# A change to a kernel

A Trainium2 kernel in raw Bass. Each change is traced through the code before it is run; then its result is given, and at the end why.

## The inputs

From the reference program:

~~~python
kernel_name = 'mk_vit_tower_d1_tok_img1024_r4_eba820'
~~~

The reference program's inputs, by name, type and shape:

~~~text
x: float32 [16, 3, 96, 96]
L0_tok_W: float32 [256, 768]
L0_tok_b: float32 [256]
L0_attn_proj_w: float32 [2, 256, 1024]
L0_attn_proj_b: float32 [2, 1024]
L0_attn_reto_w: float32 [2, 256, 256]
L0_attn_reto_b: float32 [2, 256]
L0_attn_ln1_g: float32 [2, 256]
L0_attn_ln1_b: float32 [2, 256]
L0_attn_ln2_g: float32 [2, 256]
L0_attn_ln2_b: float32 [2, 256]
L0_attn_ffn1_w: float32 [2, 256, 1024]
L0_attn_ffn1_b: float32 [2, 1024]
L0_attn_ffn2_w: float32 [2, 1024, 256]
L0_attn_ffn2_b: float32 [2, 256]
L0_attn_lnf_g: float32 [256]
L0_attn_lnf_b: float32 [256]
L0_ffn_clip_x: float32 [1]
L0_ffn_clip_down: float32 [1]
L0_ffn_w_gate: float32 [704, 256]
L0_ffn_w_up: float32 [704, 256]
L0_ffn_w_down: float32 [256, 704]
~~~

## The kernel

This version passes the check below. Parts that the changes do not touch are left out, as marked.

~~~python
from contextlib import ExitStack
import concourse.bass as bass
import numpy as np
from concourse import mybir
F32 = mybir.dt.float32
F16 = mybir.dt.float16
BF16 = mybir.dt.bfloat16
I32 = mybir.dt.int32
ALU = mybir.AluOpType
ACT = mybir.ActivationFunctionType
AX = mybir.AxisListType
P = 128
IMAGES, SEQ = 16, 36
TOKENS = IMAGES * SEQ
DIM = 256
DT = DIM // P
PATCH = 768
PT = PATCH // P
LAYERS = 2
HEADS = 16
HEAD_DIM = DIM // HEADS
FFN = 1024
FT = FFN // P
INNER = 704
IT = (INNER + P - 1) // P
TAIL = INNER - (IT - 1) * P
HALVES = 2
HALF = TOKENS // HALVES
GROUP_IMAGES = (3, 3, 2)
GROUP = 3 * SEQ
GROUP_TOKENS = [n * SEQ for n in GROUP_IMAGES]
GROUPS = len(GROUP_IMAGES)
QUADS = 4
PAIRS = HEADS // 2
SLOTS = HEADS // QUADS
QMAX = 127.0
ROUND = 1.5 * 2.0**23
EPS = 1e-5
TOK_PARTS = 3
TOK_PART = PT // TOK_PARTS
RING = 6
GELU_RING = 4
LANES = 96
BLOCKS = HALF // LANES
ADDENDS = [f"{n}_b{l}" for l in range(LAYERS) for n in ("reto", "ffn2")] + ["lnf_b"]
SPLIT_NORM_COLUMNS = [f"{n}{LAYERS - 1}" for n in ("ln1_g", "ln2_g", "ln1_b", "ln2_b")]
COLUMNS = [(n, DT) for n in ADDENDS + SPLIT_NORM_COLUMNS] + [(f"ffn1_b{l}", FT) for l in range(LAYERS)]
COLUMNS += [("tok_b", DT), ("pos", DT), ("lnf_g", DT), ("even", 1), ("odd", 1),
            ("eps", 1), ("eps_squared", 1), ("clip_x", 1), ("clip_down", 1)]
COLUMNS += [(f"{n}_b{l}", DT) for l in range(LAYERS) for n in ("q", "k", "xo")]
COLUMNS += [(f"{n}{l}", DT) for l in range(LAYERS - 1) for n in ("ln1_g", "ln1_b", "ln2_g", "ln2_b")]
COLUMN_AT = {}
_at = 0
for _n, _w in COLUMNS:
    COLUMN_AT[_n] = _at
    _at += _w
N_COLUMNS = _at
LN_OUTER, LN_FINAL, LN_QUANT = 0, 2 * LAYERS + 1, 2 * LAYERS + 2
SPLIT_LAYER = LAYERS - 1
LN_SPLIT = (2 * SPLIT_LAYER + 1, 2 * SPLIT_LAYER + 2)
SPLIT_WEIGHTS = [("proj", SPLIT_LAYER), ("ffn1", SPLIT_LAYER), ("ffn2", SPLIT_LAYER)]
CHUNKS = 8
CHUNK = DT * 4 * DIM // CHUNKS
BOUND = {w: i for i, w in enumerate(SPLIT_WEIGHTS)}
NORM_BOUNDS, GELU_BOUND, BOUNDS = 3, 5, 6
GAIN_MAXIMA, SHIFT_MAXIMA, FFN_MAXIMUM, MAXIMA = 3, 5, 7, 8
EXPONENT_BITS = 0x7F800000
EXPONENT_ONE = 1 << 23
SCALE_STEPS = 12
def layer_steps(l, before_last):
    ln1, ln2, after = 2 * l + 1, 2 * l + 2, 2 * l + 3
    a, b = range(HALVES)
    ln1_var = [("var", ln1, b)] if l else []
    outer_spread = [] if l else [("spread", LN_OUTER, b), ("lift", b)]
    gather, share = ([], []) if l == SPLIT_LAYER else ([("gather",)], [("share",)])
    final_mean = [("mean", LN_FINAL, a)] if after == LN_FINAL else []
    after_norm = [("square", LN_QUANT, a)] if after == LN_FINAL else [("affine", after, a)]
    return [
        ("q", l, a, 1), ("k", l, a, 1), ("v", l, a, 0), *ln1_var, ("scores", l, a, 0, 0),
        ("v", l, a, 1), ("scores", l, a, 0, 1), ("spread", ln1, b), ("affine", ln1, b), *outer_spread, ("v", l, a, 2),
        ("scores", l, a, 1, 0), ("xo", l, a, 0), ("retain", l, a, 0), ("scores", l, a, 1, 1), ("xo", l, a, 1),
        ("scores", l, a, 2, 0), ("q", l, b, 0), ("retain", l, a, 1), ("scores", l, a, 2, 1), ("k", l, b, 0),
        ("q", l, b, 1), ("retain", l, a, 2), ("k", l, b, 1), ("gate", l, a),
        ("scores", l, b, 0, 0), ("v", l, b, 0), ("reto", l, a, 0), ("scores", l, b, 0, 1), ("reto", l, a, 1),
        ("square", ln2, a), ("v", l, b, 1), ("scores", l, b, 1, 0), ("xo", l, b, 0), ("var", ln2, a),
        ("retain", l, b, 0), ("scores", l, b, 1, 1), ("v", l, b, 2), ("spread", ln2, a), ("affine", ln2, a),
        ("xo", l, b, 1), ("scores", l, b, 2, 0), ("ffn1", l, a, 0), ("retain", l, b, 1), ("scores", l, b, 2, 1),
        ("ffn1", l, a, 1), *gather, ("ffn1", l, a, 2), ("retain", l, b, 2), *share, ("ffn1", l, a, 3), ("gate", l, b),
        ("ffn1", l, a, 4), ("reto", l, b, 0), ("reto", l, b, 1), ("square", ln2, b), ("ffn1", l, a, 5),
        ("ffn1", l, a, 6), ("ffn1", l, a, 7), ("var", ln2, b),
        ("ffn2", l, a, 0), ("spread", ln2, b), ("affine", ln2, b), ("ffn2", l, a, 1), ("square", after, a),
        ("ffn1", l, b, 0), ("ffn1", l, b, 1), ("ffn1", l, b, 2), ("var", after, a), *final_mean,
        ("ffn1", l, b, 3), ("ffn1", l, b, 4), ("spread", after, a), *after_norm,
        ("ffn1", l, b, 5), ("ffn1", l, b, 6), ("ffn1", l, b, 7), *before_last,
    ]
def build_schedule():
    a, b = range(HALVES)
    steps = [("tok", c, m, part) for c, m, part in ((a, 0, 0), (a, 0, 1), (a, 1, 0), (a, 1, 1), (b, 0, 0))]
    steps += [("mean", LN_OUTER, a), ("square", LN_OUTER, a), ("tok", b, 0, 1), ("tok", b, 1, 0),
              ("var", LN_OUTER, a), ("tok", b, 1, 1), ("spread", 1, a), ("affine", 1, a), ("spread", LN_OUTER, a),
              ("mean", LN_OUTER, b), ("square", LN_OUTER, b), ("centre",), ("lift", a),
              ("q", 0, a, 0), ("k", 0, a, 0), ("var", LN_OUTER, b)]
    for l in range(LAYERS - 1):
        steps += layer_steps(l, [("q", l + 1, a, 0), ("k", l + 1, a, 0)])
        steps += [("ffn2", l, b, 0), ("ffn2", l, b, 1), ("square", 2 * l + 3, b)]
    l = LAYERS - 1
    steps += layer_steps(l, [("turn", 0), ("turn", 1)])
    steps += [("var", LN_QUANT, a), ("ffn2", l, b, 0), ("turn", 2), ("turn", 3), ("turn", 4), ("turn", 5),
              ("spread", LN_QUANT, a), ("ffn2", l, b, 1), ("square", LN_FINAL, b), ("var", LN_FINAL, b),
              ("mean", LN_FINAL, b), ("spread", LN_FINAL, b), ("square", LN_QUANT, b), ("var", LN_QUANT, b),
              ("spread", LN_QUANT, b)]
    steps += [("max", 0), ("fit", 0)]
    for c in range(HALVES):
        for j in range(IT):
            steps += [("swi", c, j), ("up", c, j)]
            if (c, j) == (0, 1):
                steps += [("fit", 1)]
    steps += [("max", 1)]
    steps += [("down", c, m) for c in range(HALVES) for m in range(DT)]
    return steps
SCHEDULE = build_schedule()
MEASURE_AT = {("v", 0, 0, 2): SPLIT_WEIGHTS[0], ("xo", 0, 0, 1): SPLIT_WEIGHTS[1], ("v", 0, 1, 1): SPLIT_WEIGHTS[2]}
CENTRE_AT = [("q", 0, 0, 0), ("affine", 2, 0)]
_steps = [("ffn1", 0, 0, 3 + n) for n in range(4)] + [("ffn2", 0, 0, 0)] * 4
_steps += [("ffn2", 0, 1, 0)] * 4 + [("ffn2", 0, 1, 1)] * 4 + [s for s in SCHEDULE if s[:2] == ("scores", 1)][:CHUNKS]
SPLIT_AT = {}
for _i, _s in enumerate(_steps):
    SPLIT_AT.setdefault(_s, []).append(_i)
QUANT_MEASURE_AT = {("v", 1, 0, 2): 0, ("xo", 1, 0, 1): 1, ("v", 1, 1, 1): 2}
_steps = SCHEDULE[SCHEDULE.index(("xo", 1, 1, 0)):]
INNER_AT = {s: (i % 2, i // 2) for i, s in enumerate(_steps[:2 * IT])}
DOWN_AT = {s: t for t, s in enumerate(_steps[2 * IT:2 * IT + DT])}
FFN1_SPLIT = [s[1:] for s in SCHEDULE if s[:2] == ("ffn1", SPLIT_LAYER)]
FILLS = {"max": 2, "retain": 0, "gate": 0, "affine": 0, "square": 0, "lift": 0, "fit": 0}
def drains(step):
    return 2 if step[0] in ("k", "v") or step[:2] in (("var", LN_OUTER), ("spread", LN_FINAL)) or step == ("turn", 5) else 1
def plan_ring():
    where, used, drained, at = {}, [0] * RING, [0] * RING, 0
    for step in SCHEDULE:
        fills = FILLS.get(step[0], 1)
        if step[0] == "scores":
            step, fills = step[:-1], QUADS if step[-1] == 0 else 0
        elif step[0] == "tok":
            step, fills = step[:-1], 1 if step[-1] == 0 else 0
        for n in range(fills):
            bank = at % RING
            at += 1
            used[bank] += 1
            where[step, n] = (bank, used[bank], drained[bank], drained[bank] + drains(step))
            drained[bank] += drains(step)
    return where
def tower_program(nc: bass.Bass, x_t, tok_w, columns, v_bias, decay, proj_w, reto_w, ffn1_w, ffn2_w,
                  w_gate, w_up, w_down, identity, out):
    ring = plan_ring()
    with ExitStack() as ctx:
        def sb(name, shape, dt=F32):
            return ctx.enter_context(nc.sbuf_tensor(name, shape, dt))
        def sem(name):
            return ctx.enter_context(nc.semaphore(name))
        bank = [ctx.enter_context(nc.psum_tensor(f"bank{i}", [P, 512], F32)) for i in range(RING)]
        retained = [ctx.enter_context(nc.psum_tensor(f"retained{t}", [P, 512], F32)) for t in range(DT)]
        patches = sb("patches", [P, HALVES, PT, HALF])
        tok_ws = sb("tok_ws", [P, PT, DIM])
        cols = sb("cols", [P, N_COLUMNS])
        v_bias_s = sb("v_bias_s", [P, LAYERS, DIM])
        decay_s = sb("decay_s", [GROUP, QUADS, SLOTS, GROUP])
        proj_s = sb("proj_s", [P, LAYERS, DT, 4 * DIM])
        reto_s = sb("reto_s", [P, LAYERS, DT, DIM])
        ffn1_s = sb("ffn1_s", [P, LAYERS, DT, FFN])
        ffn2_s = sb("ffn2_s", [P, LAYERS, FT, DIM])
        gate_up_s = sb("gate_up_s", [P, 2, IT, DIM])
        down_s = sb("down_s", [P, DT, INNER])
        ident = sb("ident", [P, P])
        ident16 = sb("ident16", [P, P], BF16)
        flat_weights = {("proj", 1): proj_s[:, 1].rearrange("p t m -> p (t m)")}
        for l in range(LAYERS):
            flat_weights["ffn1", l] = ffn1_s[:, l].rearrange("p t m -> p (t m)")
            flat_weights["ffn2", l] = ffn2_s[:, l].rearrange("p t m -> p (t m)")
        flat_patches = patches[:].rearrange("p c t n -> p (c t n)")
        places = [flat_patches[:, 0:CHUNKS * CHUNK]] + [flat_weights[w] for w in SPLIT_WEIGHTS[:-1]]
        flat_pairs = {w: place.bitcast(F16).rearrange("p (s n) -> p s n", s=2)
                      for w, place in zip(SPLIT_WEIGHTS, places)}
        weight_pairs = {w: pair.rearrange("p s (t m) -> p s t m", t=FT if w[0] == "ffn2" else DT)
                        for w, pair in flat_pairs.items()}
        gelu_ring = (flat_patches[:, CHUNKS * CHUNK:CHUNKS * CHUNK + GELU_RING * HALF]
                     .rearrange("p (i n) -> p i n", i=GELU_RING))
        maxima = sb("maxima", [P, MAXIMA])
        top_diagonal = sb("top_diagonal", [MAXIMA, MAXIMA])
        row_tops = sb("row_tops", [MAXIMA, 1])
        tops = sb("tops", [P, MAXIMA])
        bounds = sb("bounds", [P, BOUNDS])
        partial_bound = sb("partial_bound", [P, 1])
        exponents = sb("exponents", [P, BOUNDS])
        scales = sb("scales", [P, BOUNDS])
        inverses = sb("inverses", [P, BOUNDS])
        unscale = sb("unscale", [P, len(SPLIT_WEIGHTS)])
        split_norm = sb("split_norm", [P, 2, len(LN_SPLIT), DT])
        k_scale = sb("k_scale", [P, 2])
        k_odd_bias = sb("k_odd_bias", [P, LAYERS, DT])
        averager = sb("averager", [P, P])
        ones = sb("ones", [LANES, P])
        tok_bias = sb("tok_bias", [P, DT])
        addend_bias = sb("addend_bias", [P, len(ADDENDS), DT])
        addend_mean = sb("addend_mean", [P, LAYERS, DT + FT])
        k_even_bias = sb("k_even_bias", [P, LAYERS, DT])
        hidden = sb("hidden", [P, HALVES, DT, HALF])
        stream = sb("stream", [P, HALVES, DT, HALF])
        centred = sb("centred", [P, HALVES, DT, HALF])
        deviation = sb("deviation", [LANES, HALVES, 2, BLOCKS])
        table_call = sb("table_call", [LANES, BLOCKS])
        rstd = sb("rstd", [LANES, HALVES, 2, BLOCKS])
        gelu_s = sb("gelu_s", [P, HALVES, FT, HALF])
        rstd_diagonal = sb("rstd_diagonal", [LANES, HALVES, BLOCKS, LANES])
        normed = sb("normed", [P, HALVES, DT, HALF])
        outer_diagonal = gelu_s[0:LANES, :, 0].rearrange("p c (b n) -> p c b n", b=BLOCKS)
        squares = normed
        z = sb("z", [P, HALVES, DT, HALF])
        z_pairs = sb("z_pairs", [P, HALVES, 2, DT, HALF], F16)
        q_s = sb("q_s", [P, HALVES, DT, HALF])
        k_even = sb("k_even", [P, HALVES, DT, HALF])
        k_odd = sb("k_odd", [P, HALVES, DT, HALF])
        silu_xo = sb("silu_xo", [P, HALVES, DT, HALF])
        v_s = sb("v_s", [P, HALVES, GROUPS, PAIRS, 64])
        probs = sb("probs", [GROUP, 2, QUADS, SLOTS, GROUP])
        gated = z
        row_max = sb("row_max", [P, 2, IT])
        down_max = sb("down_max", [P, DT])
        w_scale = sb("w_scale", [P, 2, IT])
        w_inv = sb("w_inv", [P, 2, IT])
        down_scale = sb("down_scale", [P, DT])
        down_inv = sb("down_inv", [P, DT])
        gate_up_q = sb("gate_up_q", [P, 2, IT, DIM], BF16)
        down_q = sb("down_q", [P, DT, INNER], BF16)
        gate_up_t = (tok_ws[:].rearrange("p t m -> p (t m)").bitcast(BF16)[:, 0:2 * DT * INNER]
                     .rearrange("p (n t i) -> p n t i", n=2, t=DT))
        down_t = sb("down_t", [P, IT, DIM], BF16)
        clip_scale = sb("clip_scale", [P, 2])
        part_max = sb("part_max", [P, 2, HALVES * IT])
        lane_max = sb("lane_max", [P, 2])
        whole_max = sb("whole_max", [1, 2])
        act_scale = sb("act_scale", [P, 2])
        act_inv = sb("act_inv", [P, 2])
        gate_up_scale = sb("gate_up_scale", [P, 2, IT])
        out_scale = sb("out_scale", [P, DT])
        x_q = sb("x_q", [P, HALVES, DT, HALF], BF16)
        silu_g = silu_xo[:, :, 1]
        gelu_pairs = (gelu_s[:].rearrange("p c j n -> p (c j n)").bitcast(F16)
                      .rearrange("p (c j s n) -> p c j s n", c=HALVES, j=FT, s=2))
        h_mid = gelu_s[:, :, 0:IT]
        h_q = (v_s[:].rearrange("p c g h n -> p (c g h n)").bitcast(BF16)[:, 0:HALVES * IT * HALF]
               .rearrange("p (c j n) -> p c j n", c=HALVES, j=IT))
        out_s = centred
        final_centred, final_product, final_result = q_s, k_even, k_odd
        final_spread = silu_xo[:, :, 0]
        filled = [sem(f"filled{i}") for i in range(RING)]
        drained = [sem(f"drained{i}") for i in range(RING)]
        loads = {n: sem(f"load_{n}") for n in
                 (["cols", "tok_w_rest", "v_bias", "decay", "ident", "gate", "up", "down_w"]
                  + [f"{w}{p}" for p in range(TOK_PARTS) for w in ("tok_w", "x0_", "x1_")]
                  + [f"{w}{l}" for l in range(LAYERS) for w in ("proj", "reto", "ffn1", "ffn2")])}
        def per_half(name):
            return [sem(f"{name}{c}") for c in range(HALVES)]
        constants_made = sem("constants_made")
        ident16_made = sem("ident16_made")
        tok_bias_made = sem("tok_bias_made")
        k_bias_made = sem("k_bias_made")
        v_zeroed = sem("v_zeroed")
        maxima_measured = sem("maxima_measured")
        tops_spread = sem("tops_spread")
        scales_made = sem("scales_made")
        weights_scaled = sem("weights_scaled")
        high_made = sem("high_made")
        weights_split = sem("weights_split")
        z_made = per_half("z_made")
        z_split = per_half("z_split")
        stream_biased = per_half("stream_biased")
        gelu_high = sem("gelu_high")
        gelu_split = sem("gelu_split")
        stats_zeroed = sem("stats_zeroed")
        addends_summed = sem("addends_summed")
        addends_scaled = sem("addends_scaled")
        addends_centred = [sem(f"addends_centred{l}") for l in range(LAYERS)]
# ... lines 283 to 317 left out
        def col(name, t=0, n=1):
            return cols[:, COLUMN_AT[name] + t:COLUMN_AT[name] + t + n]
        def wait_filled(eng, step, n=0):
            b, use, _, _ = ring[step, n]
            eng.wait_ge(filled[b], use)
            return b
        def wait_drained(eng, step, n=0):
            b, _, _, after = ring[step, n]
            eng.wait_ge(drained[b], after)
        def wait_norm_input(eng, n, c):
            if n == LN_OUTER:
                for m in range(DT):
                    wait_drained(eng, ("tok", c, m))
            else:
                eng.wait_ge(final_scaled[c], DT)
        def norm_source(n):
            return centred if n in (LN_OUTER, 1, LN_QUANT) else stream
        def norm_result(n):
            return stream if n == LN_OUTER else normed
        def split_chunk(i):
            w, at = SPLIT_WEIGHTS[i // CHUNKS], slice(i % CHUNKS * CHUNK, (i % CHUNKS + 1) * CHUNK)
            return w, flat_weights[w][:, at], flat_pairs[w][:, :, at]
        def unscaled(kind, l):
            if (kind, l) not in SPLIT_WEIGHTS:
                return 1.0
            i = BOUND[kind, l]
            return unscale[:, i:i + 1]
        def group_columns(g):
            return slice(g * GROUP, g * GROUP + GROUP_TOKENS[g])
        def over_tiles(row):
            return row.unsqueeze(1).broadcast_to([P, DT, HALF])
        def rows(j):
            return P if j < IT - 1 else TAIL
        group_order = [s[1:] for s in SCHEDULE if s[0] == "retain"]
        halves_order = [s[1:] for s in SCHEDULE if s[0] == "gate"]
        @block.sync
        def _(sp):
            def load(name, to, source):
                sp.dma_start(to, source).then_inc(loads[name], 16)
# ... lines 357 to 384 left out
        def _(pool):
# ... lines 386 to 389 left out
            def centre_addend(l):
                pool.wait_ge(addends_scaled, l + 1)
                for i in range(DT + FT):
                    w = reto_s[:, l, i] if i < DT else ffn2_s[:, l, i - DT]
                    nc.gpsimd.tensor_scalar(w, w, addend_mean[:, l, i:i + 1], 1.0, ALU.add,
                                            ALU.mult).then_inc(addends_centred[l], 1)
            def split_weights(i):
                w, source, pair = split_chunk(i)
                pool.wait_ge(high_made, i + 1)
                nc.gpsimd.tensor_scalar(source, source, scales[:, BOUND[w]:BOUND[w] + 1], 1.0, ALU.mult,
                                        ALU.mult).then_inc(weights_scaled, 1)
                pool.wait_ge(weights_scaled, i + 1)
                nc.gpsimd.tensor_tensor(pair[:, 1], source, pair[:, 0], ALU.subtract).then_inc(weights_split, 1)
            def add_bias(l, c):
                wait_drained(pool, ("spread", 2 * l + 2, c))
                i = ADDENDS.index(f"ffn2_b{l}")
                for t in range(DT):
                    nc.gpsimd.tensor_scalar(stream[:, c, t], stream[:, c, t], addend_bias[:, i, t:t + 1], 1.0,
                                            ALU.add, ALU.mult).then_inc(stream_biased[c], 1)
            def quantise_inner(n, j):
                r, done = rows(j), 2 * j + n + 1
                pool.wait_ge(rows_inverted, 1)
                nc.gpsimd.tensor_scalar(gate_up_s[0:r, n, j], gate_up_s[0:r, n, j], w_inv[0:r, n, j:j + 1],
                                        ROUND, ALU.mult, ALU.add).then_inc(weights_rounded, 1)
                pool.wait_ge(weights_rounded, done)
                nc.gpsimd.tensor_scalar(gate_up_q[0:r, n, j], gate_up_s[0:r, n, j], -ROUND, 1.0,
                                        ALU.add, ALU.mult).then_inc(weights_quantised, 1)
            def quantise_down(t):
                pool.wait_ge(rows_inverted, 2)
                nc.gpsimd.tensor_scalar(down_s[:, t], down_s[:, t], down_inv[:, t:t + 1], ROUND,
                                        ALU.mult, ALU.add).then_inc(weights_rounded, 1)
                pool.wait_ge(weights_rounded, 2 * IT + t + 1)
                nc.gpsimd.tensor_scalar(down_q[:, t], down_s[:, t], -ROUND, 1.0, ALU.add,
                                        ALU.mult).then_inc(weights_quantised, 1)
            def lift(c):
                wait_drained(pool, ("mean", LN_OUTER, c))
                for t in range(DT):
                    nc.gpsimd.tensor_scalar(hidden[:, c, t], hidden[:, c, t], col("lnf_b", t), 1.0, ALU.add,
                                            ALU.mult).then_inc(residual_lifted[c], 1)
                wait_drained(pool, ("spread", 1, c))
                wait_drained(pool, ("spread", LN_OUTER, c))
                wait_drained(pool, ("centre",))
                i = ADDENDS.index("lnf_b")
                for t in range(DT):
                    nc.gpsimd.tensor_scalar(centred[:, c, t], centred[:, c, t], addend_bias[:, i, t:t + 1], 1.0,
                                            ALU.add, ALU.mult).then_inc(residual_lifted[c], 1)
            def add_final_norm(step):
                _, _, c = step
                pool.wait_ge(final_scaled[c], DT)
                wait_drained(pool, step)
                nc.gpsimd.tensor_tensor(final_result[:, c], z[:, c], over_tiles(final_spread[:, c]),
                                        ALU.mult).then_inc(final_made[c], 1)
                pool.wait_ge(final_made[c], 1)
                nc.gpsimd.tensor_tensor(stream[:, c], final_result[:, c], hidden[:, c],
                                        ALU.add).then_inc(residual_added[c], 1)
            for step in SCHEDULE:
                if step[0] == "lift":
                    lift(step[1])
                for i in SPLIT_AT.get(step, []):
                    split_weights(i)
                if step[:2] == ("affine", LN_SPLIT[1]):
                    add_bias(SPLIT_LAYER, step[2])
                if step[:2] == ("spread", LN_FINAL):
                    add_final_norm(step)
                if step == ("centre",):
# ... lines 455 to 463 left out
        def _(act):
            act.wait_ge(loads["cols"], 16)
            nc.scalar.activation(clip_scale[:], col("clip_x", 0, 2), ACT.Sigmoid).then_inc(clip_sigmoid, 1)
            def tok(step):
                _, c, m, part = step
                if part == 0:
                    return
                step = step[:-1]
                act.wait_ge(tok_bias_made, 1)
                b = wait_filled(act, step)
                nc.scalar.activation(hidden[:, c, m], bank[b][:, 0:HALF], ACT.Identity,
                                     bias=tok_bias[:, m:m + 1]).then_inc(drained[b], 1)
# ... lines 476 to 490 left out
            def var(step):
                _, n, c = step
                b = wait_filled(act, step)
                mean_square = bank[b][0:LANES, 0:BLOCKS]
                if n == LN_OUTER:
                    nc.scalar.activation(deviation[:, c, 0], mean_square, ACT.Sqrt, scale=1.0 + EPS,
                                         bias=col("eps_squared")[0:LANES]).then_inc(drained[b], 1)
                nc.scalar.activation(deviation[:, c, int(n == LN_OUTER)], mean_square, ACT.Sqrt,
                                     bias=col("eps")[0:LANES]).then_inc(drained[b], 1)
                if (n, c) == (LN_QUANT, 1):
                    wait_drained(act, step)
                    nc.scalar.activation(table_call[:], deviation[:, c, 0], ACT.Silu).then_inc(table_called, 1)
            def affine(step):
                _, n, c = step
                wait_drained(act, ("spread", n, c))
                if n in LN_SPLIT:
                    act.wait_ge(scales_made, SCALE_STEPS)
                for t in range(DT):
# ... lines 509 to 514 left out
                    nc.scalar.activation(to, normed[:, c, t], ACT.Identity, scale=gain,
                                         bias=bias).then_inc(affine_ready[c], 1)
            def spread(step):
                _, n, c = step
                if n == LN_FINAL:
                    b = wait_filled(act, step)
                    act.wait_ge(drained[b], ring[step, 0][2] + 1)
                    nc.scalar.activation(final_spread[:, c], bank[b][:, 0:HALF], ACT.Copy).then_inc(drained[b], 1)
            def q(step):
                _, l, c, t = step
                b = wait_filled(act, step)
                nc.scalar.activation(q_s[:, c, t], bank[b][:, 0:HALF], ACT.Identity, scale=unscaled("proj", l),
                                     bias=col(f"q_b{l}", t)).then_inc(drained[b], 1)
            def k(step):
                _, l, c, t = step
                act.wait_ge(k_bias_made, 2 * LAYERS)
                b = wait_filled(act, step)
                nc.scalar.activation(k_even[:, c, t], bank[b][:, 0:HALF], ACT.Identity,
                                     scale=k_scale[:, 0:1] if l else col("even"),
                                     bias=k_even_bias[:, l, t:t + 1]).then_inc(drained[b], 1)
            def xo(step):
                _, l, c, t = step
                b = wait_filled(act, step)
                nc.scalar.activation(silu_xo[:, c, t], bank[b][:, 0:HALF], ACT.Silu, scale=unscaled("proj", l),
                                     bias=col(f"xo_b{l}", t)).then_inc(drained[b], 1)
            def ffn1(step):
                _, l, c, j = step
                b = wait_filled(act, step)
                to = gelu_s[:, c, j]
                if l == SPLIT_LAYER:
                    i = FFN1_SPLIT.index((l, c, j))
                    to = gelu_ring[:, i % GELU_RING]
                    if i >= GELU_RING:
                        act.wait_ge(gelu_split, i - GELU_RING + 1)
                nc.scalar.activation(to, bank[b][:, 0:HALF], ACT.Gelu,
                                     scale=unscaled("ffn1", l),
                                     bias=col(f"ffn1_b{l}", j)).then_inc(drained[b], 1)
# ... lines 552 to 564 left out
            def swi(step):
                _, c, j = step
                i, r = c * IT + j, rows(j)
                act.wait_ge(products_scaled, 1)
                if i >= 2:
                    wait_drained(act, ("up", (i - 2) // IT, (i - 2) % IT))
                b = wait_filled(act, step)
                nc.scalar.activation(silu_g[0:r, i % 2], bank[b][0:r, 0:HALF], ACT.Silu,
                                     scale=gate_up_scale[0:r, 0, j:j + 1]).then_inc(drained[b], 1)
            def fit(step):
                c = step[1]
                for t in range(DT):
                    act.wait_ge(x_rounded, DT * c + t + 1)
                    nc.scalar.activation(x_q[:, c, t], normed[:, c, t], ACT.Copy,
                                         bias=-ROUND).then_inc(x_quantised, 1)
            def quantise_mid(step):
                if step == ("max", 1):
                    for i in range(HALVES * IT):
                        c, j = divmod(i, IT)
                        act.wait_ge(mid_rounded, i + 1)
                        nc.scalar.activation(h_q[:, c, j], h_mid[:, c, j], ACT.Copy,
                                             bias=-ROUND).then_inc(mid_quantised, 1)
            def split_weights(i):
                w, source, pair = split_chunk(i)
                act.wait_ge(scales_made, SCALE_STEPS)
                if i >= CHUNKS and i % CHUNKS == 0:
                    act.wait_ge(weights_split, i)
                if w[0] == "ffn2":
                    act.wait_ge(addends_centred[w[1]], DT + FT)
                nc.scalar.activation(pair[:, 0], source, ACT.Copy,
                                     scale=scales[:, BOUND[w]:BOUND[w] + 1]).then_inc(high_made, 1)
            parts = {"tok": tok, "square": square, "var": var, "spread": spread, "affine": affine, "q": q, "k": k, "xo": xo,
                     "ffn1": ffn1, "turn": turn, "swi": swi, "fit": fit, "max": quantise_mid}
            for step in SCHEDULE:
# ... lines 599 to 603 left out
        def _(dve):
# ... lines 605 to 619 left out
            def mean(step):
                _, n, c = step
                source, to = (hidden, centred) if n == LN_OUTER else (z, final_centred)
                wait_norm_input(dve, n, c)
                b = wait_filled(dve, step)
                nc.vector.tensor_tensor(to[:, c], source[:, c], over_tiles(bank[b][:, 0:HALF]),
                                        ALU.subtract).then_inc(drained[b], 1)
            def var(step):
                _, n, c = step
                dve.wait_ge(loads["ident"], 16)
                wait_drained(dve, step)
                places = 2 if n == LN_OUTER else 1
                nc.vector.reciprocal(rstd[:, c, 0:places], deviation[:, c, 0:places]).then_inc(rstd_ready[c], 1)
                dve.wait_ge(rstd_ready[c], max(1, n))
                for i, diagonal in enumerate((rstd_diagonal, outer_diagonal) if n == LN_OUTER else (rstd_diagonal,)):
                    nc.vector.tensor_tensor(
                        diagonal[:, c], ident[0:LANES, 0:LANES].unsqueeze(1).broadcast_to([LANES, BLOCKS, LANES]),
                        rstd[:, c, i].unsqueeze(2).broadcast_to([LANES, BLOCKS, LANES]),
                        ALU.mult).then_inc(diagonal_ready[c], 1)
            def spread(step):
                _, n, c = step
                b = wait_filled(dve, step)
# ... lines 642 to 653 left out
                if n == LN_QUANT:
                    wait_drained(dve, step)
                    dve.wait_ge(stats_zeroed, 2)
                    nc.vector.tensor_reduce(part_max[:, 0, c:c + 1], normed[:, c], AX.XY, ALU.max,
                                            apply_absolute_value=True).then_inc(parts_measured, 1)
            def affine(step):
                _, n, c = step
                if n not in LN_SPLIT:
                    return
                i = LN_SPLIT.index(n)
                dve.wait_ge(scales_made, SCALE_STEPS)
                wait_drained(dve, ("spread", n, c))
                for t in range(DT):
                    nc.vector.tensor_scalar(z[:, c, t], normed[:, c, t], split_norm[:, 0, i, t:t + 1],
# ... lines 668 to 674 left out
            def ffn1(step):
                _, l, c, j = step
                if l != SPLIT_LAYER:
                    return
                i, scale = FFN1_SPLIT.index((l, c, j)), scales[:, GELU_BOUND:BOUNDS]
                wait_drained(dve, step)
                nc.vector.tensor_scalar(gelu_pairs[:, c, j, 0], gelu_ring[:, i % GELU_RING], scale, None,
                                        ALU.mult).then_inc(gelu_high, 1)
                dve.wait_ge(gelu_high, i + 1)
                nc.vector.scalar_tensor_tensor(out=gelu_pairs[:, c, j, 1], in0=gelu_ring[:, i % GELU_RING],
                                               scalar=scale, in1=gelu_pairs[:, c, j, 0], op0=ALU.mult,
                                               op1=ALU.subtract).then_inc(gelu_split, 1)
            def gather(step):
                b = wait_filled(dve, step)
                nc.vector.tensor_reduce(row_tops[:], bank[b][0:MAXIMA, 0:P], AX.X, ALU.max).then_inc(drained[b], 1)
                wait_drained(dve, step)
                dve.wait_ge(loads["ident"], 16)
                nc.vector.tensor_scalar(top_diagonal[:], ident[0:MAXIMA, 0:MAXIMA], row_tops[:], None,
                                        ALU.mult).then_inc(tops_spread, 1)
# ... lines 694 to 734 left out
            def measure_weight(w):
                i = BOUND[w]
                dve.wait_ge(loads[f"{w[0]}{w[1]}"], 16)
                nc.vector.tensor_reduce(maxima[:, i:i + 1], flat_weights[w], AX.X, ALU.max,
                                        apply_absolute_value=True).then_inc(maxima_measured, 1)
            def measure_addend(l):
                dve.wait_ge(loads[f"reto{l}"], 16)
                nc.vector.tensor_reduce(addend_mean[:, l, 0:DT], reto_s[:, l], AX.X,
                                        ALU.add).then_inc(addends_summed, 1)
                dve.wait_ge(loads[f"ffn2{l}"], 16)
                nc.vector.tensor_reduce(addend_mean[:, l, DT:DT + FT], ffn2_s[:, l], AX.X,
                                        ALU.add).then_inc(addends_summed, 1)
                dve.wait_ge(addends_summed, 2 * (l + 1))
                nc.vector.tensor_scalar(addend_mean[:, l], addend_mean[:, l], -1.0 / DIM, None,
                                        ALU.mult).then_inc(addends_scaled, 1)
            def centre(step):
                b = wait_filled(dve, step)
                nc.vector.tensor_tensor(
                    addend_bias[:],
                    col(ADDENDS[0], 0, DT * len(ADDENDS)).rearrange("p (v t) -> p v t", t=DT),
                    bank[b][:, 0:len(ADDENDS)].unsqueeze(2).broadcast_to([P, len(ADDENDS), DT]),
                    ALU.subtract).then_inc(drained[b], 1)
            def k(step):
                _, l, c, t = step
                b = wait_filled(dve, step)
                dve.wait_ge(drained[b], ring[step, 0][2] + 1)
                dve.wait_ge(k_bias_made, 2 * LAYERS)
                if l:
                    dve.wait_ge(scales_made, SCALE_STEPS)
                nc.vector.tensor_scalar(k_odd[:, c, t], bank[b][:, 0:HALF], k_scale[:, 1:2] if l else col("odd"),
                                        k_odd_bias[:, l, t:t + 1], ALU.mult, ALU.add).then_inc(drained[b], 1)
            def v(step):
# ... lines 767 to 773 left out
                for odd in range(2):
                    at = 3 * HEAD_DIM * odd
                    scale = unscaled("proj", l)[0:n] if l else 1.0
                    nc.vector.scalar_tensor_tensor(out=v_s[0:n, c, g, :, at:at + HEAD_DIM],
                                                   in0=products[:, :, odd], scalar=scale, in1=bias[:, :, odd],
                                                   op0=ALU.mult, op1=ALU.add).then_inc(drained[b], 1)
            def scores(step):
                _, l, c, g, last = step
                if not last:
# ... lines 783 to 794 left out
            def gate(step):
                _, l, c = step
                dve.wait_ge(retained_ready, GROUPS * (halves_order.index((l, c)) + 1))
                for t in range(DT):
                    wait_drained(dve, ("xo", l, c, t))
                    nc.vector.tensor_tensor(gated[:, c, t], retained[t][:, 0:HALF], silu_xo[:, c, t],
                                            ALU.mult).then_inc(gated_ready, 1)
            def add_to_stream(step):
                kind, l, c, m = step
                wait_drained(dve, ("centre",))
                i = ADDENDS.index(f"{kind}_b{l}")
                if (kind, l) in SPLIT_WEIGHTS:
                    dve.wait_ge(stream_biased[c], m + 1)
                    scalar, op = unscaled(kind, l), ALU.mult
                else:
                    scalar, op = addend_bias[:, i, m:m + 1], ALU.add
                b = wait_filled(dve, step)
                nc.vector.scalar_tensor_tensor(out=stream[:, c, m], in0=bank[b][:, 0:HALF], scalar=scalar,
                                               in1=stream[:, c, m], op0=op, op1=ALU.add).then_inc(drained[b], 1)
# ... lines 814 to 873 left out
            def fit(step):
                c = step[1]
                for t in range(DT):
                    nc.vector.tensor_scalar(normed[:, c, t], normed[:, c, t], act_inv[:, 0:1], QMAX,
                                            ALU.mult, ALU.min).then_inc(x_clip_done, 1)
                for t in range(DT):
                    dve.wait_ge(x_clip_done, DT * c + t + 1)
                    nc.vector.tensor_scalar(normed[:, c, t], normed[:, c, t], -QMAX - 1.0, ROUND,
                                            ALU.max, ALU.add).then_inc(x_rounded, 1)
            def measure_mid(c, j):
                wait_drained(dve, ("up", c, j))
                nc.vector.tensor_reduce(part_max[:, 1, c * IT + j:c * IT + j + 1], h_mid[:, c, j], AX.X,
                                        ALU.max, apply_absolute_value=True).then_inc(parts_measured, 1)
# ... lines 887 to 900 left out
            def down(step):
                _, c, m = step
                dve.wait_ge(products_scaled, 2)
                dve.wait_ge(residual_added[c], 1)
                b = wait_filled(dve, step)
                nc.vector.scalar_tensor_tensor(out=out_s[:, c, m], in0=bank[b][:, 0:HALF],
                                               scalar=out_scale[:, m:m + 1], in1=stream[:, c, m],
                                               op0=ALU.mult, op1=ALU.add).then_inc(drained[b], 1)
            parts = {"mean": mean, "var": var, "spread": spread, "centre": centre, "affine": affine, "ffn1": ffn1, "gather": gather, "share": share, "k": k, "v": v, "scores": scores,
                     "gate": gate, "reto": add_to_stream, "ffn2": add_to_stream, "max": quantise, "fit": fit, "up": up,
                     "down": down}
# ... lines 912 to 921 left out
        def _(pe):
            def empty_bank(step, n=0):
                b, _, before, _ = ring[step, n]
                if before:
                    pe.wait_ge(drained[b], before)
                return b
            def product(step, weights, moving, m=P):
                b = empty_bank(step)
                n = moving[0].shape[-1]
                for i, (w, x) in enumerate(zip(weights, moving)):
                    mm = nc.tensor.matmul(bank[b][0:m, 0:n], w, x, start=(i == 0),
                                          stop=(i == len(weights) - 1))
                mm.then_inc(filled[b], 1)
            def split_product(step, weights, moving, m=P):
                b = empty_bank(step)
                n = moving[0][0].shape[-1]
                for i, ((w_high, w_low), (x_high, x_low)) in enumerate(zip(weights, moving)):
                    nc.tensor.matmul(bank[b][0:m, 0:n], w_high, x_high, start=(i == 0), stop=False)
                    nc.tensor.matmul(bank[b][0:m, 0:n], w_high, x_low, start=False, stop=False)
                    mm = nc.tensor.matmul(bank[b][0:m, 0:n], w_low, x_high, start=False,
                                          stop=(i == len(weights) - 1))
                mm.then_inc(filled[b], 1)
            def weight_tiles(w, at):
                pe.wait_ge(weights_split, CHUNKS * (SPLIT_WEIGHTS.index(w) + 1))
                pair = weight_pairs[w]
                return [(pair[:, 0, k, at], pair[:, 1, k, at]) for k in range(pair.shape[2])]
            def z_tiles(n, c, at=slice(0, HALF)):
                pe.wait_ge(affine_ready[c], DT * n)
                pe.wait_ge(z_split[c], DT * (LN_SPLIT.index(n) + 1))
                return [(z_pairs[:, c, 0, k, at], z_pairs[:, c, 1, k, at]) for k in range(DT)]
            def tile(t):
                return slice(t * P, (t + 1) * P)
# ... lines 954 to 967 left out
            def mean(step):
                _, n, c = step
                pe.wait_ge(constants_made, 1)
                wait_norm_input(pe, n, c)
                source = hidden if n == LN_OUTER else z
                product(step, [averager[:]] * DT, [source[:, c, t] for t in range(DT)])
            def var(step):
                _, n, c = step
                b = empty_bank(step)
                pe.wait_ge(squared[c], DT * max(1, n))
                for i in range(BLOCKS):
                    for t in range(DT):
                        mm = nc.tensor.matmul(bank[b][0:LANES, i:i + 1], squares[:, c, t, i * LANES:(i + 1) * LANES],
                                              averager[:, 0:1], start=(t == 0), stop=(t == DT - 1))
                mm.then_inc(filled[b], 1)
            def spread(step):
                _, n, c = step
                b = empty_bank(step)
                pe.wait_ge(constants_made, 2)
                pe.wait_ge(diagonal_ready[c], {LN_OUTER: 2, 1: 1}.get(n, n + 1))
                diagonal = outer_diagonal if n == LN_OUTER else rstd_diagonal
                mm = nc.tensor.matmul(bank[b][:, 0:HALF], ones[:],
                                      diagonal[:, c].rearrange("p b n -> p (b n)"), start=True, stop=True)
                mm.then_inc(filled[b], 1)
            def centre(step):
                pe.wait_ge(loads["cols"], 16)
                biases = col(ADDENDS[0], 0, DT * len(ADDENDS)).rearrange("p (v t) -> p t v", t=DT)
                product(step, [averager[:]] * DT, [biases[:, t] for t in range(DT)])
            def projection(step):
                kind, l, c, t = step
                at = {"q": 0, "k": 1, "xo": 3}[kind] * DIM + t * P
                if ("proj", l) in SPLIT_WEIGHTS:
                    split_product(step, weight_tiles(("proj", l), slice(at, at + P)), z_tiles(2 * l + 1, c))
                    return
                pe.wait_ge(loads[f"proj{l}"], 16)
                pe.wait_ge(affine_ready[c], DT * (2 * l + 1))
                product(step, [proj_s[:, l, k, at:at + P] for k in range(DT)], [z[:, c, k] for k in range(DT)])
            def v(step):
                _, l, c, g = step
                if ("proj", l) in SPLIT_WEIGHTS:
                    split_product(step, z_tiles(2 * l + 1, c, group_columns(g)),
                                  weight_tiles(("proj", l), slice(2 * DIM, 3 * DIM)), GROUP_TOKENS[g])
                    return
                product(step, [z[:, c, k, group_columns(g)] for k in range(DT)],
                        [proj_s[:, l, k, 2 * DIM:3 * DIM] for k in range(DT)], GROUP_TOKENS[g])
            def scores(step):
                _, l, c, g, t = step
                n, at = GROUP_TOKENS[g], group_columns(g)
                if g == 0:
                    wait_drained(pe, ("q", l, c, t))
                    wait_drained(pe, ("k", l, c, t))
                banks = [empty_bank(("scores", l, c, g), r) for r in range(QUADS)] if t == 0 else \
                    [ring[("scores", l, c, g), r][0] for r in range(QUADS)]
                for odd, keys in enumerate((k_even, k_odd)):
                    for r in range(QUADS):
# ... lines 1023 to 1026 left out
                        if t == DT - 1 and odd:
                            mm.then_inc(filled[banks[r]], 1)
            def retain(step):
                _, l, c, g = step
                n, at, i = GROUP_TOKENS[g], group_columns(g), group_order.index((l, c, g))
                half = halves_order.index((l, c))
                wait_drained(pe, ("v", l, c, g))
                for r in range(QUADS):
                    wait_drained(pe, ("scores", l, c, g), r)
                if g == 0 and half:
                    pe.wait_ge(gated_ready, DT * half)
# ... lines 1038 to 1045 left out
            def reto(step):
                _, l, c, m = step
                pe.wait_ge(addends_centred[l], DT)
                pe.wait_ge(gated_ready, DT * (halves_order.index((l, c)) + 1))
                product(step, [reto_s[:, l, k, tile(m)] for k in range(DT)], [gated[:, c, k] for k in range(DT)])
            def ffn1(step):
                _, l, c, j = step
                if l == SPLIT_LAYER:
                    split_product(step, weight_tiles(("ffn1", l), tile(j)), z_tiles(2 * l + 2, c))
                    return
                pe.wait_ge(loads[f"ffn1{l}"], 16)
                pe.wait_ge(affine_ready[c], DT * (2 * l + 2))
                product(step, [ffn1_s[:, l, k, tile(j)] for k in range(DT)], [z[:, c, k] for k in range(DT)])
            def ffn2(step):
                _, l, c, m = step
                if l != SPLIT_LAYER:
                    pe.wait_ge(addends_centred[l], DT + FT)
                    for j in range(FT):
                        wait_drained(pe, ("ffn1", l, c, j))
                    product(step, [ffn2_s[:, l, j, tile(m)] for j in range(FT)],
                            [gelu_s[:, c, j] for j in range(FT)])
                    return
                pe.wait_ge(gelu_split, FFN1_SPLIT.index((l, c, FT - 1)) + 1)
                split_product(step, weight_tiles(("ffn2", l), tile(m)),
                              [(gelu_pairs[:, c, j, 0], gelu_pairs[:, c, j, 1]) for j in range(FT)])
            def gather(step):
                pe.wait_ge(maxima_measured, 2 + len(SPLIT_WEIGHTS))
                pe.wait_ge(loads["ident"], 16)
                b = empty_bank(step)
                nc.tensor.matmul(bank[b][0:MAXIMA, 0:P], maxima[:], ident[:], start=True,
                                 stop=True).then_inc(filled[b], 1)
            def share(step):
                pe.wait_ge(tops_spread, 1)
                pe.wait_ge(constants_made, 2)
                b = empty_bank(step)
                nc.tensor.matmul(bank[b][:, 0:MAXIMA], ones[0:MAXIMA], top_diagonal[:], start=True,
                                 stop=True).then_inc(filled[b], 1)
# ... lines 1083 to 1101 left out
            def whole_max_rows(step):
                _, w = step
                pe.wait_ge(lanes_measured, w + 1)
                b = empty_bank(step, 0)
                nc.tensor.matmul(bank[b][0:1, 0:P], lane_max[:, w:w + 1], ident[:], start=True,
                                 stop=True).then_inc(filled[b], 1)
                wait_drained(pe, step, 0)
                pe.wait_ge(constants_made, 2)
                b = empty_bank(step, 1)
                nc.tensor.matmul(bank[b][:, 0:1], ones[0:1], whole_max[:, w:w + 1], start=True,
                                 stop=True).then_inc(filled[b], 1)
            def gate_or_up(step):
                kind, c, j = step
                n, r = int(kind == "up"), rows(j)
                b = empty_bank(step)
                for k in range(DT):
                    pe.wait_ge(x_quantised, DT * c + k + 1)
                    wait_drained(pe, ("turn", n * DT + k))
                    mm = nc.tensor.matmul(bank[b][0:r, 0:HALF], gate_up_t[:, n, k, j * P:j * P + r],
                                          x_q[:, c, k], start=(k == 0), stop=(k == DT - 1))
                mm.then_inc(filled[b], 1)
            def down(step):
                _, c, m = step
                wait_drained(pe, ("turn", 4))
                wait_drained(pe, ("turn", 5))
                b = empty_bank(step)
                for j in range(IT):
                    if m == 0:
                        pe.wait_ge(mid_quantised, IT * c + j + 1)
                    mm = nc.tensor.matmul(bank[b][:, 0:HALF], down_t[0:rows(j), j, tile(m)],
                                          h_q[0:rows(j), c, j], start=(j == 0), stop=(j == IT - 1))
                mm.then_inc(filled[b], 1)
            parts = {"tok": tok, "mean": mean, "var": var, "spread": spread, "centre": centre, "q": projection, "k": projection, "xo": projection,
                     "v": v, "scores": scores, "retain": retain, "reto": reto, "ffn1": ffn1, "ffn2": ffn2, "gather": gather, "share": share,
                     "turn": turn, "max": whole_max_rows, "swi": gate_or_up, "up": gate_or_up, "down": down}
            for step in SCHEDULE:
                if step[0] in parts:
                    parts[step[0]](step)
def position_vector():
    d = DIM // 2
    w = np.power(10000.0, (2.0 * np.arange(d) / d).astype(np.float32).astype(np.float64)).astype(np.float32)
    w = w.astype(np.float64)
    return np.stack([np.sin(w), np.cos(w)], axis=1).reshape(-1).astype(np.float32)
def decay_masks():
    gamma = (1.0 - 2.0 ** (-5.0 - np.arange(HEADS, dtype=np.float32))).astype(np.float32)
    at = np.arange(GROUP)
    ahead = at[None, :] - at[:, None]
    seen = (ahead >= 0) & (at[None, :] // SEQ == at[:, None] // SEQ)
    masks = np.where(seen[None], gamma.astype(np.float64)[:, None, None] ** np.maximum(ahead, 0)[None], 0.0)
    masks = masks.reshape(DT, QUADS, 2, GROUP, GROUP).transpose(3, 1, 0, 2, 4)
    return np.ascontiguousarray(masks.reshape(GROUP, QUADS, SLOTS, GROUP).astype(np.float32))
def feature_tiles(w, *lead):
    t = w.shape[-2] // P
    w = w.reshape(*w.shape[:-2], t, P, w.shape[-1])
    return np.ascontiguousarray(np.moveaxis(w, -2, 0))
def kernel(**inputs):
# ... lines 1158 to 1191 left out
    args = [nc.dram_tensor(k, v.shape, F32, kind="ExternalInput").ap() for k, v in arrays.items()]
    out = nc.dram_tensor("out_dram", (P, HALVES, DT, HALF), F32, kind="ExternalOutput").ap()
# ... lines 1194 to 1197 left out
~~~

## The check

Each version is built for the chip and then run in the instruction-level simulator with its race detector on. The run must end, and the outputs must be finite and agree with the reference within bounds. A version can fail by a data race, a semaphore race, a deadlock, NaN or inf, wrong values, a read of memory that it has not written, or a refusal by the build. The simulator fills memory that was never written with NaN and refuses most reads of bytes that still belong to an earlier tile.

## Change 1, to the kernel above

~~~diff
--- before.py
+++ after.py
@@ -76,10 +76,10 @@
     final_mean = [("mean", LN_FINAL, a)] if after == LN_FINAL else []
     after_norm = [("square", LN_QUANT, a)] if after == LN_FINAL else [("affine", after, a)]
     return [
-        ("q", l, a, 1), ("k", l, a, 1), ("v", l, a, 0), *ln1_var, ("scores", l, a, 0, 0),
-        ("v", l, a, 1), ("scores", l, a, 0, 1), ("spread", ln1, b), ("affine", ln1, b), *outer_spread, ("v", l, a, 2),
-        ("scores", l, a, 1, 0), ("xo", l, a, 0), ("retain", l, a, 0), ("scores", l, a, 1, 1), ("xo", l, a, 1),
-        ("scores", l, a, 2, 0), ("q", l, b, 0), ("retain", l, a, 1), ("scores", l, a, 2, 1), ("k", l, b, 0),
+        ("q", l, a, 1), ("k", l, a, 1), ("v", l, a, 0), *ln1_var, ("v", l, a, 1), ("scores", l, a, 0, 0),
+        ("v", l, a, 2), ("spread", ln1, b), ("affine", ln1, b), *outer_spread, ("scores", l, a, 0, 1),
+        ("xo", l, a, 0), ("scores", l, a, 1, 0), ("xo", l, a, 1), ("retain", l, a, 0), ("scores", l, a, 1, 1),
+        ("q", l, b, 0), ("scores", l, a, 2, 0), ("retain", l, a, 1), ("scores", l, a, 2, 1), ("k", l, b, 0),
         ("q", l, b, 1), ("retain", l, a, 2), ("k", l, b, 1), ("gate", l, a),
         ("scores", l, b, 0, 0), ("v", l, b, 0), ("reto", l, a, 0), ("scores", l, b, 0, 1), ("reto", l, a, 1),
         ("square", ln2, a), ("v", l, b, 1), ("scores", l, b, 1, 0), ("xo", l, b, 0), ("var", ln2, a),
~~~

### Trace

1. The single hunk rewrites three lines of `layer_steps`, used for both layers.
   - Line 1: `("v", l, a, 1)` moves ahead of `("scores", l, a, 0, 0)`.
   - Line 2: between `scores 0 0` and `scores 0 1` there now stand `("v", l, a, 2)`, `("spread", ln1, b)`, `("affine", ln1, b)` and `*outer_spread`.
   - Line 3: `xo 0`, `xo 1`, `retain 0` and the `scores 1 x` steps are re-interleaved.
   - Line 4: `("q", l, b, 0)` comes before `scores 2 0`.
   - No buffer, shape or operand changes. The ring banks, the counts on `filled`/`drained`, and the hooks keyed by step (`MEASURE_AT`, `QUANT_MEASURE_AT`) follow the new order.

2. Ring rules. `RING = 6`. `plan_ring` gives `scores` four fills when its last index is 0 and none when it is 1: `fills = QUADS if step[-1] == 0 else 0`. On PE, `scores` takes the banks at t=0, and the increment comes only at `if t == DT - 1 and odd: mm.then_inc(filled[banks[r]], 1)`, that is at t=1. So four banks stay open from t=0 to t=1, and two banks are left for steps between them.

3. Question: how many fills stand between the two halves now? In the old order, only `v 1` lay between `scores 0 0` and `scores 0 1`, one fill. In the new order for l=0, `outer_spread = [("spread", LN_OUTER, b), ("lift", b)]`. `FILLS` gives `affine` and `lift` 0, while `v` and `spread` default to 1. The fills are `v 2`, `spread 1 b` and `spread 0 b`: three, against two free banks.

4. The bank numbers, with `at` counted from zero:
   - tok a0 0, tok a1 1, tok b0 2, mean a 3, tok b1 4, var a 5.
   - spread 1 a 6, spread 0 a 7, mean b 8, centre 9, q 10, k 11, var b 12.
   - Layer 0: q1 13, k1 14, v0 15, v1 16; `ln1_var` is empty at l=0.
   - `scores 0 0` takes 17 to 20, banks 5, 0, 1, 2.
   - v2 takes 21, bank 3; spread 1 b takes 22, bank 4; spread 0 b takes 23, bank 5.
   
   Bank 5 is the bank of scores row r=0.

5. What does PE wait for at `("spread", LN_OUTER, b)`? `empty_bank` does `pe.wait_ge(drained[b], before)`. Earlier drains on bank 5 are var a with 2 (`step[:2] in (("var", LN_OUTER), ...)`), k at 11 with 2, and scores with 1. So `before` is 5. Without the scores drain the semaphore reaches 4.

6. Could the fifth drain arrive? It belongs to the scores fill, whose `filled[5]` becomes 3 only from the t=1 matmuls. Those sit in `("scores", 0, a, 0, 1)`, later in the PE loop `for step in SCHEDULE`. PE's instruction stream stops at the wait, so those matmuls are never issued. The body of the DVE `scores` is partly left out after `if not last:`. A drain belongs to a completed fill, and no other step in the plan drains bank 5 in this interval. The wait closes a cycle: PE waits for the scores drain, and that drain waits for PE's later matmul.

7. Does anything fail before that point? `v 1` and `v 2` for half a read `z` of half a, whose affine was already awaited by `q`, through `pe.wait_ge(affine_ready[c], DT * (2 * l + 1))`. Their banks 4 and 3 are guarded by `empty_bank`: `at` 10 last used bank 4 and `at` 15 last used bank 3. `spread 1 b` takes bank 4 again after v1 has drained it. `measure_weight` at `("v", 0, 0, 2)` waits for its load and writes its own column of `maxima`. The body of `spread` on DVE is partly left out, so nothing is claimed for it. No earlier fault shows.

8. Remaining places. For l=1, `outer_spread` is empty, so only `v 2` and `spread` lie between: two fills, which just fit. Between `scores 1 0` and `scores 1 1` stands `xo 1`, with `retain` filling no ring bank: one fill. Between `scores 2 0` and `scores 2 1` there is only `retain 1`: none. These interleavings do not exhaust the ring.

9. Weighing. The cycle in layer 0 depends on no timing: the bank plan is static and PE's waits are in program order. It is met early, at spread 0 b, before anything later can show. The forecast is a hang, whether it is reported at build or as a stopped simulation.

Verdict before the run: it deadlocks (chance of passing: 2 in 100).

### Result

The version deadlocked.

~~~text
DeadlockException: Deadlock detected!
simulate(): machine quiescent with 9 timeline(s) still parked — deadlock:
  Core 0: PE waits for ACT, ACT waits for PE.
  Core 0: PE is stuck at I-1597 (EventSemaphore, just before kernel.py:989): drained5 (Sem111) is 4 and must be >= 5. ACT I-349 (Activation, kernel.py:538) would add 1, but comes 1 instruction after I-347, where ACT is stuck; 34 more instructions would add to it.
  Core 0: ACT is stuck at I-347 (Activation, kernel.py:538): filled0 (Sem100) is 3 and must be >= 5. PE I-1606 (Matmult, kernel.py:1024) would add 1, but comes 8 instructions after I-1597, where PE is stuck; 31 more instructions would add to it.
  Core 0: DVE is stuck at I-783 (TensorTensor, kernel.py:652): filled5 (Sem105) is 2 and must be >= 4. PE I-1598 (Matmult, kernel.py:989) would add 1, but comes 1 instruction after I-1597, where PE is stuck; 31 more instructions would add to it.
  Core 0: PL is stuck at I-120 (EventSemaphore, just before kernel.py:434): drained5 (Sem111) is 4 and must be >= 6. ACT I-349 (Activation, kernel.py:538) would add 1, but comes 1 instruction after I-347, where ACT is stuck; 34 more instructions would add to it.
  Core 0: SP is stuck at I-80 (DMACopy, kernel.py:382): drained5 (Sem111) is 4 and must be >= 39. ACT I-349 (Activation, kernel.py:538) would add 1, but comes 1 instruction after I-34
~~~

## Trying a fix

Steps 3 to 6 found this fault. The PE line's `drained5` at 4, needing 5, at line 989 is the `spread` of `LN_OUTER` for half b, third fill inside the open `scores` pair. A repair must leave at most two fills there; only `*outer_spread` need move.

~~~diff
--- before.py
+++ after.py
@@ -78,5 +78,5 @@
     return [
         ("q", l, a, 1), ("k", l, a, 1), ("v", l, a, 0), *ln1_var, ("v", l, a, 1), ("scores", l, a, 0, 0),
-        ("v", l, a, 2), ("spread", ln1, b), ("affine", ln1, b), *outer_spread, ("scores", l, a, 0, 1),
+        ("v", l, a, 2), ("spread", ln1, b), ("affine", ln1, b), ("scores", l, a, 0, 1), *outer_spread,
         ("xo", l, a, 0), ("scores", l, a, 1, 0), ("xo", l, a, 1), ("retain", l, a, 0), ("scores", l, a, 1, 1),
         ("q", l, b, 0), ("scores", l, a, 2, 0), ("retain", l, a, 1), ("scores", l, a, 2, 1), ("k", l, b, 0),
~~~

PE now issues the second half of `scores 0 0` before it waits for bank 5, so the fifth drain can come. `v 2` and `spread 1 b` use exactly the two free banks, 3 and 4. The fill numbers stay 17 to 23, and `lift` still follows its spread. The later pairs hold at most one fill for half a. The remaining risk is an ordering in the left-out bodies of the DVE `scores` and `spread`; it looks small. Chance of passing: 90 in 100.

The patched version passed the check.

The run confirms that the cycle is gone and that the kept order of layer 1, with two fills inside its first pair, passes; the patched version was not run on a chip. The patch cures the fault and adds no wait. It gives up one part of the change: in layer 0 `("spread", LN_OUTER, b)` and `("lift", b)` again follow `("scores", l, a, 0, 1)`. The printed later pairs need no mending.

## Why change 1 failed

Steps between the two halves of `scores` may fill at most `RING - QUADS` = 2 banks, because `plan_ring` gives the pair its four banks at t=0 and PE signals them only under `if t == DT - 1 and odd`. In the original kernel only `("v", l, a, 1)` filled a bank between `("scores", l, a, 0, 0)` and `("scores", l, a, 0, 1)`; change 1 put three fills there in layer 0.

On a chip (not run) the waits form the same cycle; the Trainium skill's page on debugging hangs lists an unsatisfiable set of semaphore waits as a cause.

The trace in hindsight. The forecast of a deadlock was right, and steps 3 to 6 decided it. Step 1 is false in one count: the hunk rewrites four lines, as its own list shows, not three; the forecast does not rest on it. Step 7 makes no claim about the partly left-out `spread` on DVE, and the verdict did not need one. Step 8's count for layer 1, two fills that fit, is borne out by the patched version, which keeps that order.

To carry over. When steps are reordered around a step that holds ring banks until its last part, count for each layer the bank fills between the first and last part, expanding conditional lists such as `outer_spread`, and compare with the banks left free.
